# A change to a kernel

A Trainium2 kernel in raw Bass. Each change is traced through the code before it is run; then its result is given, and at the end why.

## The inputs

From the reference program:

~~~python
kernel_name = 'mk_seq_postln_d1_jaxref_r8_c7cab3'
_drawn_inputs = setup_inputs
def setup_inputs(seed: int=0):
    np.random.seed(seed)
    _w = jnp.asarray
    def _L0_attn_setup():
        import jax, jax.numpy as jnp
        import numpy as np
        B, S, D = (2, 256, 512)
        NH, NKV = (32, 8)
        HD = D // NH
        N_REP = NH // NKV
        key = jax.random.key(seed)
        ks = jax.random.split(key, 5)
        scale = 0.02
        return {'x': jax.random.normal(ks[0], (B, S, D), dtype=jnp.float32), 'wq': jax.random.normal(ks[1], (D, NH * HD), dtype=jnp.float32) * scale, 'wk': jax.random.normal(ks[2], (D, NKV * HD), dtype=jnp.float32) * scale, 'wv': jax.random.normal(ks[3], (D, NKV * HD), dtype=jnp.float32) * scale, 'wo': jax.random.normal(ks[4], (NH * HD, D), dtype=jnp.float32) * scale}
    _L0_attn_in = _L0_attn_setup()
    def _L0_ffn_setup():
        import jax, jax.numpy as jnp
        import numpy as np
        DIM = 512
        INTER = 1792
        SPARSITY = 32
        RANK = 16
        key = jax.random.key(seed)
        ks = jax.random.split(key, 5)
        B, T = (32, 1)
        x = jax.random.normal(ks[0], (B, T, DIM), dtype=jnp.float32)
        c1_w = jax.random.normal(ks[1], (RANK, DIM), dtype=jnp.float32) * (1.0 / np.sqrt(DIM))
        c2_w = jax.random.normal(ks[2], (INTER, RANK), dtype=jnp.float32) * (1.0 / np.sqrt(RANK))
        w1 = jax.random.normal(ks[3], (INTER, DIM), dtype=jnp.float32) * (1.0 / np.sqrt(DIM))
        w2t = jax.random.normal(ks[4], (INTER, DIM), dtype=jnp.float32) * (1.0 / np.sqrt(INTER))
        return {'x': x, 'c1_w': c1_w, 'c2_w': c2_w, 'w1': w1, 'w2t': w2t}
    _L0_ffn_in = _L0_ffn_setup()
    _d = {'L0_attn_x': _L0_attn_in['x'], 'L0_attn_wq': _L0_attn_in['wq'], 'L0_attn_wk': _L0_attn_in['wk'], 'L0_attn_wv': _L0_attn_in['wv'], 'L0_attn_wo': _L0_attn_in['wo'], 'L0_ffn_c1_w': _L0_ffn_in['c1_w'], 'L0_ffn_c2_w': _L0_ffn_in['c2_w'], 'L0_ffn_w1': _L0_ffn_in['w1'], 'L0_ffn_w2t': _L0_ffn_in['w2t']}
    _x0 = _d['L0_attn_x']
    _d['L0_attn_x'] = jax.random.normal(jax.random.fold_in(jax.random.key(seed), 1), (4, 512, 512), dtype=_x0.dtype)
    del _x0
    return _d
def setup_inputs(seed=0):
    import zlib
    import numpy as np
    out = dict(_drawn_inputs(seed))
    spreads = {}
    factors = {'L0_attn_wq': 6.906, 'L0_attn_wk': 6.764, 'L0_attn_wv': 3.314, 'L0_attn_wo': 3.225}
    for name, (base, spread) in spreads.items():
        noise = np.random.default_rng([zlib.crc32(name.encode()), seed]).standard_normal(out[name].shape)
        drawn = base * np.exp(spread * noise) if base else spread * noise
        out[name] = jnp.asarray(drawn.astype(out[name].dtype))
    for name, factor in factors.items():
        out[name] = (out[name] * factor).astype(out[name].dtype)
    return out
~~~

## The kernel

This version passes the check below. Parts that the changes do not touch are left out, as marked.

~~~python
import concourse.bass as bass
from concourse import mybir
from contextlib import ExitStack
F32 = mybir.dt.float32
F32R = mybir.dt.float32r
BF16 = mybir.dt.bfloat16
ALU = mybir.AluOpType
ACT = mybir.ActivationFunctionType
AX = mybir.AxisListType
P = 128
NB = 4
S = 512
D = 512
NH, NKV = 32, 8
HD = D // NH
REP = NH // NKV
KT = D // P
TT = S // P
KV = NKV * HD
INTER, BLK, RANK = 1792, 32, 16
MT = INTER // P
CH = 448
NC = INTER // CH
EPS = 1e-5
DMA = 16
STACK = 3 * HD
SHIFT = STACK
ROWS = STACK + 2
VW = 2 * HD
VG = NKV // 2
Q_UNIT = 2 * 2 * HD * 2 * S
K_UNIT = STACK * S
V_HALF = P * TT * VG * VW
SUMS = P * S
NU = NB * NKV
def _scratch(nc, name, n):
    return nc.dram_tensor(name, (n,), F32, kind="Internal").ap()
def _projection_memory(nc):
    with ExitStack() as ctx:
        sb = lambda name, shape, dt=F32: ctx.enter_context(nc.sbuf_tensor(name, shape, dt))
        WQ = D + 2 * KV
        return dict(
            w_raw=sb("w_raw", [P, KT, WQ]), w_h=sb("w_h", [P, KT, WQ], F32R), w_l=sb("w_l", [P, KT, WQ], F32R),
            x_raw=[sb(f"x_raw{j}", [P, KT, S]) for j in range(2)],
            x_h=[sb(f"x_h{j}", [P, KT, S], F32R) for j in range(2)],
            x_l=[sb(f"x_l{j}", [P, KT, S], F32R) for j in range(2)],
            wo_raw=sb("wo_raw", [P, REP, D]), c1_raw=sb("c1_raw", [P, KT, 80]), c2_raw=sb("c2_raw", [80, INTER]),
            parts=[sb(f"parts{j}", [P, 2, S], F32R) for j in range(3)],
            v_rows=sb("v_rows", [P, S]), v_new=sb("v_new", [P, TT, NKV, VW]))
def _attend(nc, x, xT, w_qkv, wo, c1, c2, w1, dram, x1, projection, keep):
    qs, ks, vs, sums, rden = dram
    w1_h, w1_l, c1_h, c1_l, c2_s, ident, xt_h, xt_l, u, wo_h, wo_l = keep
    w_raw, w_h, w_l, x_raw, x_h, x_l, wo_raw, c1_raw, c2_raw, parts, v_rows, v_new = projection.values()
    att_h, att_l = xt_h[1], xt_l[1]
    QR = 4
    TASKS = REP + 2
    LAST = NB * TASKS
    FRONT = LAST - TASKS
    FIRST_MAXIMA = FRONT - 8
    with ExitStack() as ctx:
        sb = lambda name, shape, dt=F32: ctx.enter_context(nc.sbuf_tensor(name, shape, dt))
        sem = lambda name: ctx.enter_context(nc.semaphore(name))
        sems = lambda name, n: [sem(f"{name}{j}") for j in range(n)]
        ps = lambda name, shape: ctx.enter_context(nc.psum_tensor(name, shape, F32))
        att, inv = sb("att", [P, REP, S]), sb("inv", [P, REP, S])
        den, inv_den = sb("den", [P, P]), sb("inv_den", [P, P])
        y = sb("y", [P, TT, D])
        x_sb = [sb(f"x_sb{j}", [P, D]) for j in range(2)]
        w1_raw = [sb(f"w1_raw{j}", [P, CH]) for j in range(2)]
        probs = [sb(f"probs{j}", [P, REP, S]) for j in range(2)]
        stage = [sb(f"stage{j}", [P, S]) for j in range(2)]
        q = [sb(f"q{j}", [P, 2, S], F32R) for j in range(QR)]
        k_ = [sb(f"k{j}", [P, S], F32R) for j in range(QR)]
        v = [sb(f"v{j}", [P, TT, VG, VW]) for j in range(2)]
        neg_max = sb("neg_max", [P, TT, 2, 2])
        max_parts = sb("max_parts", [P, TT, 2, 2, 2], F32R)
        shift = [sb(f"shift{j}", [8, S], F32R) for j in range(2)]
        stats, mv = sb("stats", [P, TT, 6]), sb("mv", [P, TT, 2])
        var, rstd, neg_half = sb("var", [P, TT]), sb("rstd", [P, TT]), sb("neg_half", [P, TT])
        ps_max = [ps(f"ps_max{j}", [P, 2, S]) for j in range(2)]
        ps_st = [ps(f"ps_st{j}", [P, S]) for j in range(2)]
        ps_pv = ps("ps_pv", [P, S])
        ps_x = ps("ps_x", [P, S])
        bank = [(*ps_st, ps_pv)[i % 3] if i < FRONT else ps_x for i in range(LAST)]
        w_in, w_high, w_split = sems("w_in", KT), sem("w_high"), sem("w_split")
        xt_in, x_high, x_split = [sems(f"xt_in{j}_", KT) for j in range(2)], sem("x_high"), sem("x_split")
        projected, high_out, evacuated = sem("projected"), sem("high_out"), sem("evacuated")
        v_copied, v_turned = sem("v_copied"), sem("v_turned")
        ones_set, part_out, v_out = sem("ones_set"), sems("part_out", 3), sem("v_out")
        pre_in, pre_zero, pre = sem("pre_in"), sem("pre_zero"), sem("pre")
        unit_in, v_in, shift_in = sems("unit_in", QR), sems("v_in", 2), sems("shift_in", QR)
        max_mm, max_red = sem("max_mm"), sem("max_red")
        max_high, max_split, max_turned, shift_ready = (sem("max_high"), sem("max_split"),
                                                        sem("max_turned"), sem("shift_ready"))
        st_mm, exp_done, pv_done, stage_ready = sem("st_mm"), sem("exp_done"), sem("pv_done"), sem("stage_ready")
        stage_out, sums_in = sems("stage_out", 2), sem("sums_in")
        rden_out, inv_in = sem("rden_out"), sem("inv_in")
        inverted, att_scaled, att_high, att_split = (sem("inverted"), sem("att_scaled"), sem("att_high"),
                                                     sem("att_split"))
        wo_done, x_in, y_ready = sem("wo_done"), sems("xr_in", 2), sem("y_ready")
        stat_done, aggr_done, var_ready, rstd_ready = (sem("stat_done"), sem("aggr_done"),
                                                       sem("var_ready"), sem("rstd_ready"))
        powers_set, x1_ready, x1_out = sem("powers_set"), sem("x1_ready"), sem("x1_out")
        w1_in, w1_high, w1_low = sems("w1_in", 2), sem("w1_high"), sem("w1_low")
        f_in, turned_mm, turned_high, turned = sems("f_in", 2), sem("turned_mm"), sem("turned_high"), sem("turned")
        LOADS = 6
        SHIFT_TASK = 3
        NEXT_X = {(0, TASKS - 1): 2, (2, 3): 3}
        LATE_AT = ((0, -1), (0, 2), (1, 0), (1, 2), (2, 0), (2, 2))
        WO_AT = ((5, 0), (5, 2), (6, 0), (6, 2))
        HIGH_AT = ((3, 2), (3, 3), (4, 0), (4, 1))
        block = ctx.enter_context(nc.Block())
        def parts_out(m, j):
            return sum(2 if i % (REP + 1) == REP else 1 for i in range(m) if i % 3 == j)
        def maxima_at(b, s):
            at = 2 * (TASKS * b + s - FIRST_MAXIMA)
            end = 16 if TASKS * b + s == FRONT - 1 else at + 2
            return [divmod(i, 8) for i in range(at, end) if i >= 0]
        def score_bank(n, r):
            return ps_max[r % 2][:, 1] if n >= NU - 2 and r >= 2 else ps_st[r % 2][:]
        def in_sbuf(b, s):
            return TASKS * b + (s + 1 if s > 1 or b == NB - 1 else 2 - s)
        def projections_done(eng):
            eng.wait_ge(evacuated, LAST)
            for j in range(3):
                eng.wait_ge(part_out[j], DMA * parts_out(NB * (REP + 1), j))
            eng.wait_ge(v_out, 2 * DMA * NB)
            eng.wait_ge(pre, 6)
        @block.sync
        def _(sp):
            def load_x(b, k):
                if b >= 2:
                    sp.wait_ge(x_split, KT * (b - 1))
                sp.dma_start(x_raw[b % 2][:, k], xT[b, k * P:(k + 1) * P]).then_inc(xt_in[b % 2][k], DMA)
            def store_projection(b, s):
                sp.wait_ge(evacuated, in_sbuf(b, s))
                if s == 0:
                    for f in range(2):
                        at = (2 * b + f) * V_HALF
                        sp.dma_start(vs[at:at + V_HALF].rearrange("(p k g c) -> p k g c", p=P, k=TT, g=VG),
                                     v_new[:, :, f * VG:(f + 1) * VG]).then_inc(v_out, DMA)
                    return
                s -= 1
                j = ((REP + 1) * b + s) % 3
                src = parts[j][:].bitcast(F32)
                if s < REP:
                    dst = qs[b * NKV * Q_UNIT:(b + 1) * NKV * Q_UNIT].rearrange(
                        "(p a s j t) -> a j p s t", p=P, a=2, s=2, j=2)[s % 2, s // 2]
                    sp.dma_start(dst, src).then_inc(part_out[j], DMA)
                else:
                    dst = ks[b * NKV * K_UNIT:(b + 1) * NKV * K_UNIT].rearrange("(p s t) -> p s t", p=P, s=3)
                    sp.dma_start(dst[:, 0], src[:, 0]).then_inc(part_out[j], DMA)
                    sp.dma_start(dst[:, 1:3], src).then_inc(part_out[j], DMA)
            def load_unit(n):
                j, b = n % QR, n // NKV
                if n >= QR:
                    sp.wait_ge(pv_done, TT * (n - QR + 1))
                elif n == 0:
                    sp.wait_ge(ones_set, 2 * QR + 1)
                if n % NKV == 0:
                    for i in range(3):
                        sp.wait_ge(part_out[i], DMA * parts_out((b + 1) * (REP + 1), i))
                q_src = qs[n * Q_UNIT:(n + 1) * Q_UNIT].rearrange("(d a s t) -> a s d t", d=HD, a=2, s=2)
                k_src = ks[n * K_UNIT:(n + 1) * K_UNIT].rearrange("(d s t) -> s d t", d=HD, s=3)
                for a in range(2):
                    for dst, src in ((q[j][64 * a:64 * a + 2 * HD], q_src[a]),
                                     (q[j][64 * a + 2 * HD:64 * a + STACK], q_src[a, 0]),
                                     (k_[j][64 * a:64 * a + STACK], k_src)):
                        sp.dma_start(dst.bitcast(F32), src).then_inc(unit_in[j], DMA)
            def load_v(f):
                if f >= 2:
                    sp.wait_ge(pv_done, TT * VG * (f - 1))
                sp.wait_ge(v_out, 2 * DMA * (f // 2 + 1))
                sp.dma_start(v[f % 2][:].rearrange("p k g c -> p (k g c)"),
                             vs[f * V_HALF:(f + 1) * V_HALF].rearrange("(p c) -> p c", p=P)).then_inc(v_in[f % 2], DMA)
            def send_shift(n):
                sp.wait_ge(shift_ready, n + 1)
                for a in range(2):
                    sp.dma_start(q[n % QR][64 * a + SHIFT:64 * a + SHIFT + 2].bitcast(F32),
                                 shift[n % 2][4 * a:4 * a + 4].bitcast(F32)
                                 ).then_inc(shift_in[n % QR], DMA)
            def store_unit(n):
                sp.wait_ge(stage_ready, n + 1)
                sp.dma_start(sums[n * SUMS:(n + 1) * SUMS].rearrange("(p t) -> p t", p=P), stage[n % 2][:]
                             ).then_inc(stage_out[n % 2], DMA)
            def load_sums(n):
                b, g = n // NKV, n % NKV
                if g == 0 and b:
                    sp.wait_ge(att_split, REP * b)
                sp.wait_ge(stage_out[n % 2], DMA * (n // 2 + 1))
                src = sums[n * SUMS:(n + 1) * SUMS].rearrange("(r h d t) -> h d r t", r=REP, h=2, d=HD)
                sp.dma_start(att[HD * g:HD * (g + 1)], src[0]).then_inc(sums_in, DMA)
                sp.dma_start(den[HD * g:HD * (g + 1)], src[1, 0].rearrange("r (n t) -> r n t", t=P)
                             ).then_inc(sums_in, DMA)
            def spread_reciprocals(b):
                at = b * NH * S
                sp.wait_ge(inverted, b + 1)
                sp.dma_start(rden[at:at + NH * S].rearrange("(p t) -> p t", p=P), inv_den[:]).then_inc(rden_out, DMA)
                sp.wait_ge(rden_out, DMA * (b + 1))
                sp.dma_start(inv[:].rearrange("p r t -> p (r t)"),
                             rden[at:at + NH * S].rearrange("(g o t) -> g o t", g=NKV, o=1).broadcast_to(
                                 [NKV, HD, REP * S])).then_inc(inv_in, DMA)
            def load_residual(b, t):
                i = b * TT + t
                if i >= 2:
                    sp.wait_ge(y_ready, i - 1)
                sp.dma_start(x_sb[i % 2][:], x[i * P * D:(i + 1) * P * D].rearrange("(p d) -> p d", p=P)
                             ).then_inc(x_in[i % 2], DMA)
            def store_x1(b):
                sp.wait_ge(x1_ready, TT * (b + 1))
                sp.dma_start(x1[b * S * D:(b + 1) * S * D].rearrange("(t p d) -> p t d", t=TT, p=P),
                             y[:]).then_inc(x1_out, DMA)
            def load_f(t):
                if t < 2:
                    sp.wait_ge(y_ready, TT * (NB - 1))
                    sp.wait_ge(x1_out, DMA)
                else:
                    sp.wait_ge(turned_mm, t - 1)
                sp.dma_start(x_sb[t % 2][:], x1[t * P * D:(t + 1) * P * D].rearrange("(p d) -> p d", p=P)
                             ).then_inc(f_in[t % 2], DMA)
# ... lines 221 to 223 left out
            for k in range(KT):
                load_x(1, k)
            for k in range(KT):
                load_x(2, k)
            for b in range(NB - 1):
                for s in range(TASKS):
                    store_projection(b, s)
                    if b == NB - 2 and s == SHIFT_TASK:
                        send_shift(0)
                    if b == 1 and s in (1, 3):
                        load_unit(1 + (1, 3).index(s))
                if b == 0:
                    load_unit(0)
                if b == 1:
                    load_v(0)
                    load_v(1)
                    for k in range(KT):
                        load_x(3, k)
            for n in range(NU):
                b, g = n // NKV, n % NKV
                if n == NU - 1:
                    load_f(0)
                    load_f(1)
                if n:
                    store_unit(n - 1)
                if n + 3 < NU:
                    load_unit(n + 3)
                if g % VG == 1 and 1 < n // VG + 1 < 2 * NB:
                    load_v(n // VG + 1)
                if n + 1 < NU:
                    send_shift(n + 1)
                for t in range(TT):
                    if b and WO_AT[t][0] == g + 1:
                        load_residual(b - 1, t)
                if n == NU - 1:
                    load_f(2)
                    load_f(3)
                for t in range(TASKS):
                    if not b and LATE_AT[t][0] == g:
                        store_projection(NB - 1, t)
                if n == 4:
                    projections_done(sp)
                for i in {2: (), 3: (), 4: (n - 4, n - 3, n - 2)}.get(g, (n - 2,)):
                    if 0 <= i < NU - NKV:
                        load_sums(i)
                if b and g == 2:
                    spread_reciprocals(b - 1)
                if b > 1 and g == 0:
                    store_x1(b - 2)
            store_unit(NU - 1)
            store_x1(NB - 2)
            for j in range(2):
                sp.wait_ge(stage_out[j], NU // 2 * DMA)
            sp.wait_ge(x1_out, (NB - 1) * DMA)
        @block.gpsimd
        def _(pool):
            nc.gpsimd.memset(neg_half[:], -0.5).then_inc(powers_set, 1)
            nc.gpsimd.memset(c1_raw[:], 0.0).then_inc(pre_zero, 1)
            nc.gpsimd.memset(c2_raw[:], 0.0).then_inc(pre_zero, 1)
            pool.dma_start(wo_raw[:], wo.rearrange("(r p) n -> p r n", p=P)).then_inc(pre_in, DMA)
            pool.wait_ge(pre_zero, 2)
            for n in range(3):
                pool.dma_start(c1_raw[:, :, 32 * n:32 * n + RANK],
                               c1.rearrange("(k p) n -> p k n", p=P)).then_inc(pre_in, DMA)
                pool.dma_start(c2_raw[32 * n:32 * n + RANK, :], c2).then_inc(pre_in, DMA)
            pool.wait_ge(pre_in, 7 * DMA)
            nc.gpsimd.tensor_copy(wo_h[:], wo_raw[:]).then_inc(pre, 1)
            nc.gpsimd.tensor_copy(c1_h[:], c1_raw[:]).then_inc(pre, 1)
            nc.gpsimd.tensor_copy(c2_s[:], c2_raw[:]).then_inc(pre, 1)
            pool.wait_ge(pre, 3)
            nc.gpsimd.tensor_tensor(wo_l[:], wo_raw[:], wo_h[:].bitcast(F32), ALU.subtract).then_inc(pre, 1)
            nc.gpsimd.tensor_tensor(c1_l[:], c1_raw[:], c1_h[:].bitcast(F32), ALU.subtract).then_inc(pre, 1)
            pool.wait_ge(pre, 5)
            nc.gpsimd.tensor_tensor(c2_s[64:80], c2_raw[64:80], c2_s[64:80].bitcast(F32),
                                    ALU.subtract).then_inc(pre, 1)
            w1_v = w1.rearrange("(k p) n -> p k n", p=P)
            projections_done(pool)
            def load_w1(i):
                if i >= 2:
                    pool.wait_ge(w1_low, i - 1)
                pool.dma_start(w1_raw[i % 2][:], w1_v[:, i // NC, (i % NC) * CH:(i % NC + 1) * CH]
                               ).then_inc(w1_in[i % 2], DMA)
            load_w1(0)
            for i in range(KT * NC):
                if i + 1 < KT * NC:
                    load_w1(i + 1)
                k, c = i // NC, i % NC
                pool.wait_ge(w1_in[i % 2], DMA * (i // 2 + 1))
                nc.gpsimd.tensor_copy(w1_h[:, k, c * CH:(c + 1) * CH], w1_raw[i % 2][:]).then_inc(w1_high, 1)
                pool.wait_ge(w1_high, i + 1)
                nc.gpsimd.tensor_tensor(w1_l[:, k, c * CH:(c + 1) * CH], w1_raw[i % 2][:],
                                        w1_h[:, k, c * CH:(c + 1) * CH].bitcast(F32),
                                        ALU.subtract).then_inc(w1_low, 1)
            pool.wait_ge(powers_set, 1)
            for b in range(NB - 1):
                pool.wait_ge(inv_in, DMA * (b + 1))
                for r in range(REP):
                    nc.gpsimd.tensor_tensor(att[:, r], att[:, r], inv[:, r], ALU.mult).then_inc(att_scaled, 1)
                for r in range(REP):
                    pool.wait_ge(att_high, REP * b + r + 1)
                    nc.gpsimd.tensor_tensor(att_l[:, r], att[:, r], att_h[:, r].bitcast(F32), ALU.subtract
                                            ).then_inc(att_split, 1)
                pool.wait_ge(var_ready, b + 1)
                nc.gpsimd.tensor_tensor(rstd[:], var[:], neg_half[:], ALU.pow).then_inc(rstd_ready, 1)
        @block.scalar
        def _(act):
            def high_x(b, k):
                act.wait_ge(xt_in[b % 2][k], DMA * (b // 2 + 1))
                if b >= 2 and k == 0:
                    act.wait_ge(projected, TASKS * (b - 1))
                nc.scalar.activation(x_h[b % 2][:, k], x_raw[b % 2][:, k], ACT.Copy).then_inc(x_high, 1)
            def copy_v(b):
                act.wait_ge(projected, TASKS * b + 1)
                if b:
                    act.wait_ge(v_turned, b)
                nc.scalar.activation(v_rows[:], bank[TASKS * b][:], ACT.Copy).then_inc(v_copied, 1)
            def high_projection(b, s):
                i = TASKS * b + s
                m = (REP + 1) * b + s - 1
                act.wait_ge(projected, i + 1)
                if m >= 3:
                    act.wait_ge(part_out[m % 3], DMA * parts_out(m, m % 3))
                nc.scalar.activation(parts[m % 3][:, 0], bank[i][:], ACT.Copy).then_inc(high_out, 1)
            def turn_shift(n):
                act.wait_ge(max_turned, n + 1)
                if n >= 2:
                    act.wait_ge(shift_in[(n - 2) % QR], 2 * DMA * ((n - 2) // QR + 1))
                nc.scalar.activation(shift[n % 2][:], ps_x[0:8], ACT.Copy).then_inc(shift_ready, 1)
            def take_sums(n):
                act.wait_ge(pv_done, TT * (n + 1))
                if n >= 2:
                    act.wait_ge(stage_out[n % 2], DMA * (n // 2))
                nc.scalar.activation(stage[n % 2][:], ps_pv[:], ACT.Copy).then_inc(stage_ready, 1)
            def high_att(b, r):
                act.wait_ge(att_scaled, REP * b + r + 1)
                if b and r == 0:
                    act.wait_ge(wo_done, TT * b)
                nc.scalar.activation(att_h[:, r], att[:, r], ACT.Copy).then_inc(att_high, 1)
            for k in range(KT):
                high_x(0, k)
                act.wait_ge(w_in[k], DMA)
                nc.scalar.activation(w_h[:, k], w_raw[:, k], ACT.Copy).then_inc(w_high, 1)
            for k in range(KT):
                high_x(1, k)
            for b in range(NB - 1):
                copy_v(b)
                for s in range(1, TASKS):
                    high_projection(b, s)
                    if b == NB - 2 and s == SHIFT_TASK:
                        turn_shift(0)
                    if (b, s) in NEXT_X:
                        for k in range(KT):
                            high_x(NEXT_X[b, s], k)
            copy_v(NB - 1)
            for n in range(NU):
# ... lines 379 to 392 left out
                        if n:
                            take_sums(n - 1)
                    if kt == 1 and n + 1 < NU:
                        turn_shift(n + 1)
            take_sums(NU - 1)
        @block.vector
        def _(dve):
            def low_x(b, k):
                dve.wait_ge(x_high, KT * b + k + 1)
                nc.vector.tensor_tensor(x_l[b % 2][:, k], x_raw[b % 2][:, k], x_h[b % 2][:, k].bitcast(F32),
                                        ALU.subtract).then_inc(x_split, 1)
            def row_max(n, i):
                dve.wait_ge(max_mm, 8 * n + i + 1)
                if n and i == 0:
                    dve.wait_ge(max_split, n)
                nc.vector.tensor_reduce(neg_max[:, i // 2, :, i % 2], ps_max[i % 2][:], AX.X, ALU.max,
                                        negate=True).then_inc(max_red, 1)
            def split_max(n):
                dve.wait_ge(max_red, 8 * (n + 1))
                if n:
                    dve.wait_ge(max_turned, n)
                nc.vector.tensor_copy(max_parts[:, :, :, 0], neg_max[:]).then_inc(max_high, 1)
                dve.wait_ge(max_high, n + 1)
                nc.vector.tensor_tensor(max_parts[:, :, :, 1], neg_max[:], max_parts[:, :, :, 0].bitcast(F32),
                                        ALU.subtract).then_inc(max_split, 1)
            def invert(b):
                dve.wait_ge(sums_in, 2 * DMA * NKV * (b + 1))
                if b:
                    dve.wait_ge(rden_out, DMA * b)
                nc.vector.reciprocal(inv_den[:], den[:]).then_inc(inverted, 1)
            def add_tile(b, t):
                i = b * TT + t
                dve.wait_ge(wo_done, i + 1)
                dve.wait_ge(x_in[i % 2], DMA * (i // 2 + 1))
                if b and t == 0:
                    dve.wait_ge(x1_out, DMA * b)
                nc.vector.tensor_tensor(y[:, t], ps_x[:], x_sb[i % 2][:], ALU.add).then_inc(y_ready, 1)
                dve.wait_ge(y_ready, i + 1)
                nc.vector.bn_stats(stats[:, t], y[:, t]).then_inc(stat_done, 1)
                dve.wait_ge(stat_done, i + 1)
                nc.vector.bn_aggr(mv[:, t], stats[:, t]).then_inc(aggr_done, 1)
            def variance(b):
                dve.wait_ge(aggr_done, TT * (b + 1))
                nc.vector.tensor_scalar(var[:], mv[:, :, 1], EPS, None, ALU.add).then_inc(var_ready, 1)
            def norm(b, t):
                dve.wait_ge(rstd_ready, b + 1)
                nc.vector.tensor_scalar(y[:, t], y[:, t], mv[:, t, 0:1], rstd[:, t:t + 1],
                                        ALU.subtract, ALU.mult).then_inc(x1_ready, 1)
            def evacuate(b, s):
                i = TASKS * b + s
                if s:
                    m = (REP + 1) * b + s - 1
                    dve.wait_ge(high_out, m + 1)
                    nc.vector.tensor_tensor(parts[m % 3][:, 1], bank[i][:], parts[m % 3][:, 0].bitcast(F32),
                                            ALU.subtract).then_inc(evacuated, 1)
                else:
                    dve.wait_ge(v_turned, b + 1)
                    if b:
                        dve.wait_ge(v_out, 2 * DMA * b)
                    nc.vector.tensor_copy(v_new[:, :, :, 0:HD],
                                          ps_x[:].rearrange("p (k g d) -> p k g d", k=TT, g=NKV)
                                          ).then_inc(evacuated, 1)
            for j in range(QR):
                for a in range(2):
                    nc.vector.memset(k_[j][64 * a + 32:64 * a + 64].bitcast(F32), 1.0).then_inc(ones_set, 1)
            nc.vector.memset(v_new[:, :, :, HD:VW], 1.0).then_inc(ones_set, 1)
            for k in range(KT):
                low_x(0, k)
                dve.wait_ge(w_high, k + 1)
                nc.vector.tensor_tensor(w_l[:, k], w_raw[:, k], w_h[:, k].bitcast(F32),
                                        ALU.subtract).then_inc(w_split, 1)
            for k in range(KT):
                low_x(1, k)
            for b in range(NB - 1):
                for s in range(TASKS):
                    if s < 2:
                        evacuate(b, 1 - s)
                    else:
                        evacuate(b, s)
                    for n, i in maxima_at(b, s):
                        row_max(n, i)
                        if (n, i) == (0, 7):
                            split_max(0)
                    if (b, s) in NEXT_X:
                        for k in range(KT):
                            low_x(NEXT_X[b, s], k)
            split_max(1)
            for n in range(NU):
                b, g = n // NKV, n % NKV
                if n + 2 < NU:
                    for i in range(8):
                        row_max(n + 2, i)
                        if not b and i % 2 == 0 and (g, i // 2) in LATE_AT[1:]:
                            evacuate(NB - 1, LATE_AT.index((g, i // 2)))
                        if not b and i % 2 == 0 and (g, i // 2 - 1) == LATE_AT[0]:
                            evacuate(NB - 1, 0)
                        if b and (g, i) == (2, 0):
                            invert(b - 1)
                        if b and i % 2 == 0 and (g, i // 2) in WO_AT:
                            add_tile(b - 1, WO_AT.index((g, i // 2)))
                        if b and g == 7 and i >= 4:
                            norm(b - 1, i - 4)
                    split_max(n + 2)
                if b and g == 6:
                    if n + 2 >= NU:
                        for t in range(2, TT):
                            add_tile(b - 1, t)
                    variance(b - 1)
                if n == NU - 1:
                    for t in range(TT):
                        norm(b - 1, t)
            for t in range(TT):
                dst = [part[0][:, :, t * P:(t + 1) * P] for part in (xt_h, xt_l)]
                src = ps_max[t % 2][:, 0].rearrange("p (k t) -> p k t", k=KT)
                dve.wait_ge(turned_mm, t + 1)
                nc.vector.tensor_copy(dst[0], src).then_inc(turned_high, 1)
                dve.wait_ge(turned_high, t + 1)
                nc.vector.tensor_tensor(dst[1], src, dst[0].bitcast(F32), ALU.subtract).then_inc(turned, 1)
            dve.wait_ge(turned_mm, TT + 1)
            nc.vector.tensor_copy(u[:], ps_max[0][0:80, 0]).then_inc(turned_high, 1)
            dve.wait_ge(turned_high, TT + 1)
            nc.vector.tensor_tensor(u[32:32 + RANK], ps_max[0][32:32 + RANK, 0],
                                    u[32:32 + RANK].bitcast(F32), ALU.subtract).then_inc(turned, 1)
        @block.tensor
        def _(pe):
            def project(b, s):
                i = TASKS * b + s
                xs, ws = (x_h, x_h, x_l), (w_h, w_l, w_h)
                if i >= 3:
                    pe.wait_ge(evacuated, i - 2 if i < FRONT else i)
                at = (s - 1) * P if s else D + KV
                for k in range(KT):
                    if s == 0:
                        pe.wait_ge(x_split, KT * b + k + 1)
                        if b == 0:
                            pe.wait_ge(w_split, k + 1)
                    for n in range(3):
                        last = nc.tensor.matmul(bank[i][:], ws[n][:, k, at:at + P], xs[n][b % 2][:, k],
                                                start=(k == 0 and n == 0), stop=(k == KT - 1 and n == 2))
                last.then_inc(projected, 1)
            def turn_v(b):
                pe.wait_ge(v_copied, b + 1)
                if 0 < b < NB - 1:
                    pe.wait_ge(evacuated, in_sbuf(b - 1, 0))
                for t in range(TT):
                    last = nc.tensor.transpose(ps_x[:, t * P:(t + 1) * P], v_rows[:, t * P:(t + 1) * P], ident[:])
                last.then_inc(v_turned, 1)
            def scores(n, i, a):
                if n >= NU:
                    return
                if a == 0:
                    if i == 0:
                        pe.wait_ge(unit_in[n % QR], LOADS * DMA * (n // QR + 1))
                    if 8 * n + i >= 2:
                        pe.wait_ge(max_red, 8 * n + i - 1)
                t, j = i // 2, i % 2
                mm = nc.tensor.matmul(ps_max[i % 2][:, a], q[n % QR][64 * a:64 * a + STACK, j, t * P:(t + 1) * P],
                                      k_[n % QR][64 * a:64 * a + STACK, :], start=True, stop=True)
                if a == 1:
                    mm.then_inc(max_mm, 1)
            def turn_max(n):
# ... lines 554 to 558 left out
                elif n == 0:
                    pe.wait_ge(evacuated, in_sbuf(NB - 2, 0))
                else:
                    pe.wait_ge(evacuated, FRONT + sum(at <= (n - 1, 1) for at in LATE_AT))
                if n >= 1:
                    pe.wait_ge(shift_ready, n)
# ... lines 565 to 568 left out
            def scores_t(n, kt, r):
# ... lines 570 to 572 left out
                if i < 2:
                    pe.wait_ge(evacuated, FRONT - 2 + i)
                elif n < NU - 2 or (n, kt) == (NU - 2, 0):
                    pe.wait_ge(exp_done, i - 1)
                    if r == 2 and n == NU - 2:
                        pe.wait_ge(max_red, 8 * NU)
                else:
                    pe.wait_ge(exp_done, i - 3)
                a, j = r % 2, r // 2
                nc.tensor.matmul(score_bank(n, r), k_[n % QR][64 * a:64 * a + ROWS, kt * P:(kt + 1) * P],
                                 q[n % QR][64 * a:64 * a + ROWS, j, :], start=True, stop=True).then_inc(st_mm, 1)
            def weigh(n, kt):
# ... lines 585 to 588 left out
                elif kt == 0:
                    pe.wait_ge(evacuated, FRONT)
                if kt == 0 and g == 0:
                    pe.wait_ge(v_in[f % 2], DMA * (f // 2 + 1))
# ... lines 593 to 596 left out
            def project_out(b, t, turns):
                i = b * TT + t
                if t == 0:
                    pe.wait_ge(att_split, REP * (b + 1))
                    if b == 0:
                        pe.wait_ge(pre, 6)
                if i:
                    pe.wait_ge(y_ready, i)
# ... lines 605 to 610 left out
            def turn_x(t):
                pe.wait_ge(f_in[t % 2], DMA * (t // 2 + 1))
                if t >= 2:
                    pe.wait_ge(turned, t - 1)
                elif t == 0:
                    pe.wait_ge(max_red, 8 * NU)
                for k in range(KT):
                    last = nc.tensor.transpose(ps_max[t % 2][:, 0, k * P:(k + 1) * P], x_sb[t % 2][:, k * P:(k + 1) * P],
                                               ident[:])
                last.then_inc(turned_mm, 1)
# ... lines 621 to 666 left out
def _feed_forward(nc, x, x1, out, w2, sums, rden, keep, ident16, first):
    w1_h, w1_l, c1_h, c1_l, c2_s, ident, xt_h, xt_l, u, wo_h, wo_l = keep
    att_h, att_l = xt_h[1], xt_l[1]
    U = TT
    W2_OWN = MT - REP
    marks = lambda c, t: TT + 1 + c * TT + t
    with ExitStack() as ctx:
        sb = lambda name, shape, dt=F32: ctx.enter_context(nc.sbuf_tensor(name, shape, dt))
        sem = lambda name: ctx.enter_context(nc.semaphore(name))
        ps = lambda name, shape, dt=F32: ctx.enter_context(nc.psum_tensor(name, shape, dt))
# ... lines 677 to 713 left out
        def slot_steps(b, m):
# ... lines 715 to 720 left out
            if b == 0:
                ahead = {9: (0, 1), 10: (2, 3), 11: (U, marks(0, 0)), 12: (marks(0, 1), marks(0, 2)),
                         13: (marks(0, 3),)}
                if 4 <= m < 4 + TT:
                    out.append(("wo", NB - 1, m - 4))
            else:
                ahead = {2: (0,), 3: (1,), 4: (2,), 5: (3,), **late}
            if b < NB - 1:
                out += [("prep", b + 1, s) for s in ahead.get(m, ())]
            return out
        ORDER = [("prep", 0, marks(0, t)) for t in range(TT)]
        ORDER += [step for b in range(NB) for m in range(MT) for step in slot_steps(b, m)]
        def w2_tile(own, late, m):
            return own[:, m] if m < W2_OWN else late[:, m - W2_OWN]
        def number(b, s, kind="prep"):
            return ORDER.index((kind, b, s)) if (kind, b, s) in ORDER else -1
        def halves(n):
            return sum(step[0] == "prep" for step in ORDER[:n + 1])
        @block.sync
        def _(sp):
            def load_x(b, t):
                i = b * TT + t
                if i >= TT + 2:
                    bb, tt = divmod(i - 2, TT)
                    sp.wait_ge(prep_mm, number(bb, tt) + 1)
                sp.dma_start(x_sb[t % 2][:], x1[i * P * D:(i + 1) * P * D].rearrange("(p d) -> p d", p=P)
                             ).then_inc(x_in[t % 2], DMA)
            def load_w2(m):
                if m >= 2:
                    sp.wait_ge(w2_low, m - 1)
                sp.dma_start(w2_raw[m % 2][:], w2[m * P:(m + 1) * P]).then_inc(w2_in[m % 2], DMA)
            def load_y(round_, src):
                if round_ > 1:
                    sp.wait_ge(out_sent, DMA * (round_ - 1))
                elif round_:
                    sp.wait_ge(x1_out, DMA)
                else:
                    sp.wait_ge(att_split, REP)
                sp.dma_start(y[:], src.rearrange("(t p d) -> p t d", t=TT, p=P)).then_inc(y_in, DMA)
            def store(round_, dst, done):
                sp.wait_ge(out_ready, TT * (round_ + 1))
                sp.dma_start(dst.rearrange("(t p d) -> p t d", t=TT, p=P), y[:]).then_inc(done, DMA)
# ... lines 763 to 778 left out
            for b in range(NB):
                for m in range(MT):
                    if b == 0 and m == 2:
                        load_y(0, flat(x, NB - 1))
                    at = 7 if b == 0 else 0
                    if b + 1 < NB and at <= m < at + TT:
                        load_x(b + 1, m - at)
# ... lines 786 to 799 left out
            sp.wait_ge(out_sent, (NB - 1 + TT) * DMA)
        @block.gpsimd
        def _(pool):
            nc.gpsimd.memset(neg_half[:], -0.5).then_inc(half_set, 1)
            def low_w2(m):
                pool.wait_ge(w2_high, m + 1)
                nc.gpsimd.tensor_tensor(w2_tile(w2_l, wo_l, m), w2_raw[m % 2][:],
                                        w2_tile(w2_h, wo_h, m).bitcast(F32), ALU.subtract).then_inc(w2_low, 1)
            def low_g(b, m):
                i = b * MT + m
                pool.wait_ge(g_high, i + 1)
                if i >= 2:
                    pool.wait_ge(out_mm, i - 1)
                nc.gpsimd.tensor_tensor(g_l[m % 2][:], picked[m % 2][:], g_h[m % 2][:].bitcast(F32),
                                        ALU.subtract).then_inc(g_ready, 1)
            def root(round_):
                pool.wait_ge(var_ready, round_ + 1)
                nc.gpsimd.tensor_tensor(rstd[:], var[:], neg_half[:], ALU.pow).then_inc(rstd_ready, 1)
            pool.wait_ge(half_set, 1)
            low_w2(0)
            for b in range(NB):
                for m in range(MT):
                    low_g(b, m)
                    if b == 0 and m + 1 < MT:
                        low_w2(m + 1)
                    if m == (1 if b else 8):
                        root(b)
            root(NB)
        @block.scalar
        def _(act):
            def turn(b, m):
                i = b * MT + m
                act.wait_ge(mask_turned, i + 1)
                if i >= 2:
                    act.wait_ge(z_done, i - 1)
                nc.scalar.activation(mask_t[m % 2][:], ps_t[:], ACT.Copy).then_inc(mask_t_ready, 1)
            def relu(b, m):
                i = b * MT + m
                act.wait_ge(h_done, i + 1)
                if i >= 2:
                    act.wait_ge(picked_ready, i - 1)
                nc.scalar.activation(act_r[m % 2][:], ps_h[:], ACT.Relu).then_inc(relu_ready, 1)
            def high_g(b, m):
                i = b * MT + m
                act.wait_ge(picked_ready, i + 1)
                if i >= 2:
                    act.wait_ge(out_mm, i - 1)
                nc.scalar.activation(g_h[m % 2][:], picked[m % 2][:], ACT.Copy).then_inc(g_high, 1)
            def high_w2(m):
                act.wait_ge(w2_in[m % 2], DMA * (m // 2 + 1))
                if m == W2_OWN - REP:
                    act.wait_ge(att_scaled, REP)
                if m == W2_OWN:
                    act.wait_ge(prep_mm, number(NB - 1, TT - 1, "wo") + 1)
                nc.scalar.activation(w2_tile(w2_h, wo_h, m), w2_raw[m % 2][:], ACT.Copy).then_inc(w2_high, 1)
# ... lines 855 to 869 left out
        def _(dve):
            def step(kind, b, s, bank):
# ... lines 872 to 881 left out
                if s < TT:
# ... lines 883 to 889 left out
                    dve.wait_ge(prep_half, half)
                    nc.vector.tensor_tensor(dst[1], src, dst[0].bitcast(F32), ALU.subtract).then_inc(prep_done, 1)
                elif s == U:
                    nc.vector.tensor_copy(u[:], bank[0:80]).then_inc(prep_half, 1)
                    dve.wait_ge(prep_half, half)
                    nc.vector.tensor_tensor(u[32:32 + RANK], bank[32:32 + RANK],
                                            u[32:32 + RANK].bitcast(F32), ALU.subtract).then_inc(prep_done, 1)
                else:
                    c, t = divmod(s - TT - 1, TT)
                    src = bank[:, 0:CH].rearrange("p (n k) -> p n k", k=BLK)
# ... lines 900 to 907 left out
            def pick(b, m):
                i = b * MT + m
                dve.wait_ge(z_done, i + 1)
                dve.wait_ge(relu_ready, i + 1)
                if i >= 2:
                    dve.wait_ge(g_ready, i - 1)
                nc.vector.scalar_tensor_tensor(picked[m % 2][:], ps_z[:], 1.0, act_r[m % 2][:], ALU.is_equal,
                                               ALU.mult).then_inc(picked_ready, 1)
            def add(b):
                dve.wait_ge(y_in, DMA * (b + 2))
                dve.wait_ge(out_mm, MT * (b + 1))
                for t in range(TT):
                    nc.vector.tensor_tensor(y[:, t], ps_out[t][:], y[:, t], ALU.add).then_inc(y_ready, 1)
            def statistics(b):
                for t in range(TT):
                    dve.wait_ge(y_ready, TT * b + t + 1)
                    nc.vector.bn_stats(stats[:, t], y[:, t]).then_inc(stat_done, 1)
                variance(b + 1)
            def variance(round_):
                for t in range(TT):
                    dve.wait_ge(stat_done, TT * round_ + t + 1)
                    nc.vector.bn_aggr(mv[:, t], stats[:, t]).then_inc(aggr_done, 1)
                dve.wait_ge(aggr_done, TT * (round_ + 1))
                nc.vector.tensor_scalar(var[:], mv[:, :, 1], EPS, None, ALU.add).then_inc(var_ready, 1)
            def norm(round_):
                dve.wait_ge(rstd_ready, round_ + 1)
                for t in range(TT):
                    nc.vector.tensor_scalar(y[:, t], y[:, t], mv[:, t, 0:1], rstd[:, t:t + 1],
                                            ALU.subtract, ALU.mult).then_inc(out_ready, 1)
            for t in range(TT):
                step("prep", 0, marks(0, t), (ps_prep, ps_z)[t % 2])
# ... lines 939 to 941 left out
            for b in range(NB):
                for m in range(MT):
# ... lines 944 to 960 left out
                    if (b, m) == (0, 2):
                        for r in range(REP):
                            dve.wait_ge(att_high, r + 1)
                            nc.vector.tensor_tensor(att_l[:, r], y[:, r], att_h[:, r].bitcast(F32), ALU.subtract
                                                    ).then_inc(att_split, 1)
                    if (b, m) == (0, 8):
# ... lines 967 to 978 left out
        def _(pe):
            def step(kind, b, s, bank, banks=1):
# ... lines 981 to 995 left out
                elif s == U:
                    pe.wait_ge(prep_done, n)
                    for k in range(KT):
                        for i, (c, xx) in enumerate(((c1_h, xt_h), (c1_l, xt_h), (c1_h, xt_l))):
                            last = nc.tensor.matmul(bank[0:80], c[:, k], xx[b % 2][:, k],
                                                    start=(k == 0 and i == 0), stop=(k == KT - 1 and i == 2))
                else:
                    c, t = divmod(s - TT - 1, TT)
                    if b:
# ... lines 1005 to 1008 left out
            def turn_mask(b, m):
                i = b * MT + m
                pe.wait_ge(prep_done, number(b, marks(-(-(m + 1) * P // CH) - 1, TT - 1)) + 1)
                if i:
                    pe.wait_ge(mask_t_ready, i)
                for t in range(TT):
                    last = nc.tensor.transpose(ps_t[:, t * P:(t + 1) * P], mask[:, t, m * P:(m + 1) * P], ident16[:])
                last.then_inc(mask_turned, 1)
# ... lines 1017 to 1029 left out
            def first_marks(b, m):
                i = b * MT + m
                pe.wait_ge(mask_t_ready, i + 1)
                if i:
                    pe.wait_ge(picked_ready, i)
                nc.tensor.matmul(ps_z[:], first[:], mask_t[m % 2][:], start=True, stop=True).then_inc(z_done, 1)
# ... lines 1036 to 1077 left out
def _constants(nc, ident, ident16, first):
    with ExitStack() as ctx:
        step = ctx.enter_context(nc.semaphore("const_step"))
        ones = ctx.enter_context(nc.sbuf_tensor("const_f", [P, P], F32))
        block = ctx.enter_context(nc.Block())
        @block.gpsimd
        def _(pool):
            nc.gpsimd.memset(ident[:], 0.0).then_inc(step, 1)
            nc.gpsimd.memset(ones[:], 0.0).then_inc(step, 1)
            pool.wait_ge(step, 2)
            nc.gpsimd.affine_select(out=ident[:], in_=ident[:], compare_op=ALU.not_equal, fill=1.0, base=0,
                                    pattern=[[-1, P]], channel_multiplier=1).then_inc(step, 1)
            nc.gpsimd.affine_select(out=ones[:], in_=ones[:], compare_op=ALU.is_ge, fill=-2.0, base=0,
                                    pattern=[[-1, P]], channel_multiplier=1).then_inc(step, 1)
            pool.wait_ge(step, 4)
            nc.gpsimd.affine_select(out=ones[:].rearrange("p (n k) -> p n k", k=BLK),
                                    in_=ones[:].rearrange("p (n k) -> p n k", k=BLK), compare_op=ALU.is_ge,
                                    fill=0.0, base=0, pattern=[[-BLK, P // BLK], [0, BLK]],
                                    channel_multiplier=1).then_inc(step, 1)
            pool.wait_ge(step, 5)
            nc.gpsimd.affine_select(out=ones[:], in_=ones[:], compare_op=ALU.not_equal, fill=1.0, base=0,
                                    pattern=[[-1, P]], channel_multiplier=1).then_inc(step, 1)
            pool.wait_ge(step, 6)
            nc.gpsimd.tensor_copy(ident16[:], ident[:]).then_inc(step, 1)
            nc.gpsimd.tensor_copy(first[:], ones[:]).then_inc(step, 1)
def build(nc, x, xT, w_qkv, wo, c1, c2, w1, w2, out):
    dram = (_scratch(nc, "q_stacks", NU * Q_UNIT), _scratch(nc, "k_stacks", NU * K_UNIT),
# ... lines 1105 to 1107 left out
    with ExitStack() as ctx:
        sb = lambda name, shape, dt=F32: ctx.enter_context(nc.sbuf_tensor(name, shape, dt))
# ... lines 1110 to 1124 left out
def kernel(L0_attn_x, L0_attn_wq, L0_attn_wk, L0_attn_wv, L0_attn_wo, L0_ffn_c1_w, L0_ffn_c2_w, L0_ffn_w1,
# ... lines 1126 to 1140 left out
    args = [nc.dram_tensor(name, a.shape, mybir.dt.from_np(a.dtype), kind="ExternalInput").ap()
            for name, a in arrays.items()]
    out = nc.dram_tensor("out", (NB * S * D,), F32, kind="ExternalOutput").ap()
# ... lines 1144 to 1147 left out
~~~

## The check

Each version is built for the chip and then run in the instruction-level simulator with its race detector on. The run must end, and the outputs must be finite and agree with the reference within bounds. A version can fail by a data race, a semaphore race, a deadlock, NaN or inf, wrong values, a read of memory that it has not written, or a refusal by the build. The simulator fills memory that was never written with NaN and refuses most reads of bytes that still belong to an earlier tile.

## Change 1, to the kernel above

~~~diff
--- before.py
+++ after.py
@@ -56,7 +56,7 @@
     TASKS = REP + 2
     LAST = NB * TASKS
     FRONT = LAST - TASKS
-    FIRST_MAXIMA = FRONT - 8
+    FIRST_MAXIMA = FRONT - 9
     with ExitStack() as ctx:
         sb = lambda name, shape, dt=F32: ctx.enter_context(nc.sbuf_tensor(name, shape, dt))
         sem = lambda name: ctx.enter_context(nc.semaphore(name))
@@ -104,7 +104,7 @@
         w1_in, w1_high, w1_low = sems("w1_in", 2), sem("w1_high"), sem("w1_low")
         f_in, turned_mm, turned_high, turned = sems("f_in", 2), sem("turned_mm"), sem("turned_high"), sem("turned")
         LOADS = 6
-        SHIFT_TASK = 3
+        SHIFT_TASK = 2
         NEXT_X = {(0, TASKS - 1): 2, (2, 3): 3}
         LATE_AT = ((0, -1), (0, 2), (1, 0), (1, 2), (2, 0), (2, 2))
         WO_AT = ((5, 0), (5, 2), (6, 0), (6, 2))
@@ -296,6 +296,12 @@
             pool.wait_ge(pre, 5)
             nc.gpsimd.tensor_tensor(c2_s[64:80], c2_raw[64:80], c2_s[64:80].bitcast(F32),
                                     ALU.subtract).then_inc(pre, 1)
+            pool.wait_ge(pre, 6)
+            pool.wait_ge(x_split, KT * (NB - 1))
+            for k in range(KT):
+                pool.wait_ge(x_high, KT * (NB - 1) + k + 1)
+                nc.gpsimd.tensor_tensor(x_l[(NB - 1) % 2][:, k], x_raw[(NB - 1) % 2][:, k],
+                                        x_h[(NB - 1) % 2][:, k].bitcast(F32), ALU.subtract).then_inc(x_split, 1)
             w1_v = w1.rearrange("(k p) n -> p k n", p=P)
             projections_done(pool)
             def load_w1(i):
@@ -465,17 +471,17 @@
                 low_x(1, k)
             for b in range(NB - 1):
                 for s in range(TASKS):
-                    if s < 2:
-                        evacuate(b, 1 - s)
-                    else:
+                    if s:
                         evacuate(b, s)
+                    if s == 1:
+                        evacuate(b, 0)
                     for n, i in maxima_at(b, s):
                         row_max(n, i)
                         if (n, i) == (0, 7):
                             split_max(0)
-                    if (b, s) in NEXT_X:
-                        for k in range(KT):
-                            low_x(NEXT_X[b, s], k)
+                if b == 0:
+                    for k in range(KT):
+                        low_x(2, k)
             split_max(1)
             for n in range(NU):
                 b, g = n // NKV, n % NKV
~~~

### Trace

1. The diff, hunk by hunk.
 - `FIRST_MAXIMA`: FRONT - 8 becomes FRONT - 9. This shifts `maxima_at`, so `ps_max`, `neg_max`, `max_red`, `max_split`.
 - `SHIFT_TASK`: 3 becomes 2. This moves `send_shift(0)`, `turn_shift(0)` and, presumably, the tensor queue's `turn_max(0)` (`ps_x`, `shift[0]`, `q[0]`).
 - GpSimd: waits on `pre`, `x_split` 12 and `x_high` 13..16, then four subtractions into `x_l[1]` that increment `x_split`.
 - Vector: `evacuate(b, 1)` moves from s=0 to s=1, ahead of `evacuate(b, 0)`. `low_x(2, k)` stays at the end of b=0, and `low_x(3, k)` at (2,3) is removed.

2. Constants: REP=4, TASKS=6, LAST=24, FRONT=18, KT=4, NB=4. The first maxima index goes from 10 to 9.
 `maxima_at` by index 6b+s: 9 (1,3) gives items 0,1; 10 gives 2,3; 11 gives 4,5; 12 (2,0) gives 6,7; 13 gives 8,9; 14 gives 10,11; 15 gives 12,13; 16 gives 14,15. At 17, `at` = 16 and `end` = 16, so the list is empty. All 16 items occur once and in order. Below index 9, the values i are negative and are filtered.

3. Is unit 0 present for scores at index 9? `scores(0, 0, 0)` waits `unit_in[0] >= 96`. The sync queue issues `load_unit(0)` after the b=0 stores. That needs `ones_set` 9 (8+1 early memsets) and the batch-0 `part_out` counts. The last b=0 store needs `evacuated >= in_sbuf(0,5)` = 6, reached by Vector in b=0. Nothing there needs a tensor step of (1,3) or later. Unit 1 is first used at index 13. `load_unit(1)` is issued after `store_projection(1,1)`, needing `evacuated` 7, which Vector reaches at (1,1). Both are covered by explicit waits.

4. Vector order of maxima and evacuations. In batches 0 to 2, increments of `evacuated` still run (b,1), (b,0), (b,2)...(b,5), so `in_sbuf` (1 for s=1, 2 for s=0) still matches. The new fact is at (2,0): `row_max(0,6)`, `row_max(0,7)` and `split_max(0)` precede `evacuate(2,1)`. Could this block the tensor queue from issuing score items 6 and 7? At that point Vector has given 12 increments. `project` needs i-2: index 12 needs 10, 13 needs 11, 14 needs 12. `turn_v(2)` needs `in_sbuf(1,0)` = 8 and `v_copied` 3. The tensor main loop is left out, but even if it issued two projections ahead of these scores, 12 would suffice. No cycle follows from the printed waits.

5. The middle trip (0,0) and (1,0): Vector now does nothing at s=0. `project(0,3)`, i=3, needs `evacuated` 1, and i=4 needs 2. Both come at s=1 once `high_out` 1 and `v_turned` 1 arrive. `evacuate(0,1)` is still first in line, so it is not delayed behind the turn of V. The wait for i=6b+3 counts only (b,1), while its bank held (b,0). That bank is read by Scalar's `copy_v(b)`, which precedes `high_projection(b,1)` in Scalar's strict FIFO, and `evacuate(b,1)` waits on that `high_out`. This chain is untouched.

6. Semaphores of the maxima. `split_max(0)` waits `max_red` 8, whose increments come from Vector at indices 9..12. `row_max(1,0)` at index 13 waits `max_split` 1, given at index 12. After the loop, `split_max(1)` waits `max_red` 16, last given at index 16, and `max_turned` 1. `neg_max` is thus not overwritten before its split.

7. `SHIFT_TASK` 2. `turn_max(0)` writes `ps_x`, which turned V of batch 2 occupies. It waits `in_sbuf(NB - 2, 0)` = 14, which is reached at Vector (2,1) when `evacuate(2,0)` has read `ps_x`. Vector's (2,1) needs `high_out` 11 and `v_turned` 3. Scalar gives `high_out` 11 at (2,1), before `turn_shift(0)` after (2,2). So Scalar waiting for `max_turned` 1 does not hold up count 14. Part of `turn_max` is left out, as is its call, so the placement beside `project(2,2)` is unseen. `project(2,2)` itself needs 12, which is available.
 The sync queue waits `shift_ready` 1 after storing (2,2). Does Scalar need a later store first? `high_projection(2,2)` has m=11 and needs slot 2's m=8, a batch-1 store. No later store is needed.

8. Who next writes `ps_x`? `project(3,0)`, i=18, waits `evacuated` 18. That needs `high_out` for (2,5), issued by Scalar after `turn_shift(0)` read `ps_x`. Scalar is strict FIFO, and the Vector wait closes the read against the write. `send_shift(0)` writes `q[0]` rows 48..49 and 112..113, while the score matmuls of maxima read only 48 rows per half: disjoint.

9. The GpSimd subtraction. Operands are SBUF fp32 and float32r of shape [128,512], the same types as the existing `wo_l` subtraction, and no PSUM is involved. Reads: `x_raw[1][:, k]` lands through `xt_in[1][k]`, waited by Scalar before `x_high` 13+k, on which GpSimd waits. `x_h[1][:, k]` is written by that same Scalar instruction. Write: `x_l[1]` was read by `project(1, *)`. Scalar's `high_x(3, 0)` waits `projected` 12 first, so `x_high` 13 carries that order. The earlier Vector write of `x_l[1]` is covered by `x_split` 12.

10. Could `x_split` now be met by the wrong engine? Vector gives 1..12. GpSimd waits for 12 before adding 13..16, so the two producers are strictly ordered. The sync waits are 4 and 8, met by Vector only. The tensor waits for b=3 are 13..16, each after the matching k. Four GpSimd instructions write different columns and read nothing the others write, so unsynchronised Q7 cores do not matter. Each increment marks completion over all eight cores, as the Trainium skill's GPSIMD reference states.

11. Can GpSimd deadlock? `x_split` 12 needs `low_x(2)`, placed after the b=0 loop, the same position as (0,5). It needs `x_high` 12 from Scalar at (0,5), with `projected` 6. `x_high` 16 needs Scalar at (2,3). That needs `load_x(3)`, which the sync queue issues after b=1, waiting `x_split` 8. GpSimd's earlier work depends only on its own DMAs. The tensor queue first needs GpSimd at `project(3,0)`, and none of the waits leading to `x_high` 16 depend on that.

12. The removed Vector `low_x(3)` carried waits `x_high` 13..16, now taken by GpSimd. Does any later reuse of projection memory lose its order? `projections_done` waits `evacuated` 24, which implies batch-3 matmuls, hence `x_split` 16, hence GpSimd's reads and writes complete. The layout in `build` is left out, but this order holds before w1 loading and before the sync queue's sum loads.

13. Weighing. No printed line gives a missing order, a repeated maximum or a cycle. The riskiest new access is GpSimd's write of `x_l[1]` with a shared `x_split`. It is closed by `pool.wait_ge(x_split, KT * (NB - 1))` and the `x_high` wait behind Scalar's `projected` 12. The residual risk lies in the left-out tensor loop. The forecast is a pass.

Verdict before the run: it passes the check (chance of passing: 88 in 100).

### Result

The version passed the check.

## Why change 1 passed

A near version failed with a data race:

~~~text
RaceCondition: Serialization hazard (Pool instruction with Q7 core 0 reading SBUF partitions 64-79 then Pool instruction with Q7 core 4 reading SBUF partitions 64-79): the earlier instruction is Pool instruction #30 and engine Pool is only synchronized with Pool instructions through #29 when the current instruction issues; two Q7 cores both reading, or both writing, the same 16 SBUF partitions at the same time can corrupt data and hang the Pool engine (seen on trn2 hardware). Make the Pool engine wait for the earlier instruction's completion before it issues the current one.
Earlier instruction:
[cut]
~~~

From that version to this one:

~~~diff
--- before.py
+++ after.py
@@ -297,4 +297,5 @@
             nc.gpsimd.tensor_tensor(c2_s[64:80], c2_raw[64:80], c2_s[64:80].bitcast(F32),
                                     ALU.subtract).then_inc(pre, 1)
+            pool.wait_ge(pre, 6)
             pool.wait_ge(x_split, KT * (NB - 1))
             for k in range(KT):
~~~

The tightest spot is the start of the new GpSimd block. Just before it, the subtraction into `c2_s[64:80]` has operands starting at partition 64, so Q7 core 0 serves partitions 64-79. The first added `tensor_tensor` works on `x_l[(NB - 1) % 2][:, k]` and `x_raw`, starting at partition 0, where core 4 serves 64-79. Two different cores would then read the same 16 partitions. The rule that this needs a completion wait comes from the message. The Trainium skill's GPSIMD reference adds that consecutive Pool instructions are no barrier between cores.

Here `pool.wait_ge(pre, 6)` closes it: the sixth `pre` increment is that of the `c2_s` subtraction. The near version lacks only this line. Its waits on `x_split` and `x_high` follow Vector and Scalar work that does not depend on the `c2_s` subtraction, and the last `pre` wait is for 5. That fits "only synchronized with Pool instructions through #29" with #30 outstanding; #30 is likely the `c2_s` subtraction. Before the change, `projections_done(pool)` with its `eng.wait_ge(pre, 6)` stood directly after that subtraction; the added block now stands between them.

The four added subtractions all start at partition 0, so each core keeps its own partitions. `x_l[1]` itself is ordered by `x_split` 12 and by Scalar's `projected` 12 behind `x_high` 13.

The trace in hindsight. The forecast was right, but the closest risk was not examined. Steps 9 to 11 settle the data order, the `x_split` counts and the deadlock question. Step 1 lists the wait on `pre`, yet no step asks what it orders.

Step 10 is false in its reason: "write different columns and read nothing the others write, so unsynchronised Q7 cores do not matter". By the message, two cores both reading the same 16 partitions is already a hazard. The four are safe among themselves because all their operands start at partition 0 and they also write different columns and read nothing the others write. The step also leaves out the neighbour before them, which starts at 64.

The other counts hold on recount. Steps 4 and 7 leaned on the unseen tensor loop and part of `turn_max`; the result settles those doubts for the simulator. A chip run is not run.

To carry over. When GpSimd compute instructions are inserted next to one whose operands start at another partition, map each Q7 core from each start partition and find a completion wait between the two, even if they share no data. Check whether the insertion now sits ahead of the wait that used to follow the earlier instruction.
